# A change to a kernel

A Trainium2 kernel in raw Bass. Each change is traced through the code before it is run; then its result is given, and at the end why.

## The kernel

This version passes the check below. Parts that the changes do not touch are left out, as marked.

~~~python
from contextlib import ExitStack
import concourse.bass as bass
from concourse import mybir
ALU = mybir.AluOpType
ACT = mybir.ActivationFunctionType
AX = mybir.AxisListType
F32 = mybir.dt.float32
BF16 = mybir.dt.bfloat16
I32 = mybir.dt.int32
U32 = mybir.dt.uint32
LN_EPS = 1e-5
MASKED = -1e30
def loop_by(unroll, eng, count, step):
    rest = count % unroll
    for n in range(unroll + rest):
        step(n, n % unroll)
    with eng.Fori(1, count // unroll) as i:
        for n in range(rest, rest + unroll):
            step(unroll * i + n, n % unroll)
def fusion_program(nc, x, txt, ln1_g, ln1_b, w_patch, b_patch, ln2_g, ln2_b, cls_token, pos_emb,
                   w_attn, w_proj, gate_w, w1, b1, w2, b2, out):
    B, C, HH, _ = x.shape
    S, E = txt.shape[1:]
    PS = 16
    G = HH // PS
    T = 1 + G * G + S
    R = B * G
    PD = C * PS * PS
    PC = PD // 128
    EC = E // 128
    H, DK = 16, E // 16
    X, _, F = w1.shape
# ... lines 33 to 40 left out
    HG = 4
    NG = H // HG
    sorted_rows = nc.dram_tensor("sorted_rows", [NBLK * SLOT, ROW], F32)
    patch_rows = nc.dram_tensor("patch_rows", [R, G, E], F32)
    out_rows = out.rearrange("b t d -> (b t) d")
    with ExitStack() as ctx:
        def sb(name, shape, dt=F32):
            return ctx.enter_context(nc.sbuf_tensor(name, shape, dt))
        def sem(name):
            return ctx.enter_context(nc.semaphore(name))
# ... lines 51 to 54 left out
        def carver(room):
            taken = [0]
            def carve(width):
                taken[0] += width
                assert taken[0] <= room.shape[1]
                return room[:, taken[0] - width:taken[0]]
            return carve
        carve = carver(experts[:, X - 4:X - 1, :].rearrange("p e n -> p (e n)"))
        px = carve(C * PS * HH).rearrange("p (c n) -> p c n", c=C)[0:R]
        pxn = carve(2 * PD).rearrange("p (s n) -> p s n", s=2)[0:R]
        w_patch_sb = carve(PC * E).rearrange("p (c e) -> p c e", c=PC)
        w_nat = carve(4 * EC * E).rearrange("p (n e) -> p n e", n=4 * EC)
        b1_nat = carve(128)[0:X * FC]
        probs = experts[:, X - 1, 0:2 * H * T].rearrange("p (s h t) -> p s h t", s=2, h=H)[0:T]
        WORK = 7184
        work = sb("work", [128, WORK])
        carve = carver(work[:, :])
        pxT = carve(2 * PC * R).rearrange("p (s c r) -> p s c r", s=2, c=PC)
        pz = carve(2 * E).rearrange("p (s n) -> p s n", s=2)[0:R]
        b_patch_bc = carve(E)[0:R]
        ln2_g_bc = carve(E)[0:R]
        ln2_b_bc = carve(E)[0:R]
        pos_bc = carve(G * E).rearrange("p (w n) -> p w n", w=G)[0:R]
        cls_pos = carve(2 * E).rearrange("p (s n) -> p s n", s=2)[0:1]
        carve = carver(work[:, :])
# ... lines 80 to 87 stand in the diff
        x2 = carve(4 * E).rearrange("p (s n) -> p s n", s=2)[0:T]
        x2T = carve(EC * T).rearrange("p (k t) -> p k t", k=EC)
        carve = carver(work[:, :])
        hid = carve(2 * F).rearrange("p (s n) -> p s n", s=2)
        actT = carve(2 * F).rearrange("p (s c t) -> p s c t", s=2, c=FC)
        blk_out = carve(2 * E).rearrange("p (s n) -> p s n", s=2)
        blkT = carve(2 * E).rearrange("p (s c t) -> p s c t", s=2, c=EC)
        blk_in = carve(RING * ROW).rearrange("p (s n) -> p s n", s=RING)
        attn_w = sb("attn_w", [128, EC * 3 * E + EC * E])
        w_attnT = attn_w[:, 0:EC * 3 * E].rearrange("p (k n) -> p k n", k=EC)
        w_projT = attn_w[:, EC * 3 * E:].rearrange("p (k n) -> p k n", k=EC)
        b2_bc = attn_w[:, 0:X * E].rearrange("p (x e) -> p x e", x=X)
        gate_sb = sb("gate_sb", [128, EC, X])
        b1T = sb("b1T", [128, X * FC])
        ident = sb("ident", [128, 128])
        ident_bf = sb("ident_bf", [T, T], BF16)
# ... lines 104 to 112 stand in the diff
        px_six = sb("px_six", [R, G, C, 6])
        pz_six = sb("pz_six", [R, G, 6])
        pmv = sb("pmv", [R, G, 2])
        prs = sb("prs", [R, G, 2])
        zmv = sb("zmv", [R, G, 2])
        zrs = sb("zrs", [R, G, 2])
        six1 = sb("six1", [T, B, 6])
# ... lines 120 to 124 left out
        smax = sb("smax", [T, 2, H])
        rsum = sb("rsum", [T, H])
        logits = sb("logits", [T, B, X])
# ... lines 128 to 143 left out
        pos = sb("pos", [T, B], I32)
# ... lines 145 to 147 left out
        blk_ex = sb("blk_ex", [1, NBLK], I32)
        empty_row = sb("empty_row", [128, ROW])
        ones_f = sb("ones_f", [T, X])
        bank = [ctx.enter_context(nc.psum_tensor(f"bank{i}", [128, 512], F32)) for i in range(8)]
# ... lines 152 to 157 left out
        ld_tok = sem("ld_tok")
        ld_w = [sem(f"ld_w{e}") for e in range(X)]
        st_patch = [sem("st_patch0"), sem("st_patch1")]
        st_empty = sem("st_empty")
        st_rows = sem("st_rows")
        ld_blk = [sem(f"ld_blk{s}") for s in range(RING)]
        ld_b2 = sem("ld_b2")
# ... lines 165 to 172 stand in the diff
        px_rstd = sem("px_rstd")
        px_norm = sem("px_norm")
        px_T = sem("px_T")
        px_Tcopied = sem("px_Tcopied")
        pz_ps = sem("pz_ps")
        pz_biased = sem("pz_biased")
        pz_stats = sem("pz_stats")
# ... lines 180 to 188 left out
        wT_ps = sem("wT_ps")
        wT_copied = sem("wT_copied")
        ln1_chain = sem("ln1_chain")
        ln1_stats = sem("ln1_stats")
        ln1_pool = sem("ln1_pool")
        xn_scaled = sem("xn_scaled")
        xn_ready = sem("xn_ready")
# ... lines 196 to 202 stand in the diff
        max_done = sem("max_done")
        shifted = sem("shifted")
        exp_done = sem("exp_done")
        pT_ps = sem("pT_ps")
        pT_copied = sem("pT_copied")
        pv_ps = sem("pv_ps")
        rsum_done = sem("rsum_done")
        o_done = sem("o_done")
        oT_ps = sem("oT_ps")
        oT_copied = sem("oT_copied")
        proj_ps = sem("proj_ps")
        resid_done = sem("resid_done")
        ln2_chain = sem("ln2_chain")
        ln2_stats = sem("ln2_stats")
        ln2_pool = sem("ln2_pool")
        x2n_ready = sem("x2n_ready")
        x2_kept = sem("x2_kept")
        x2T_ps = sem("x2T_ps")
        x2T_copied = sem("x2T_copied")
        logit_ps = sem("logit_ps")
        logit_kept = sem("logit_kept")
# ... lines 224 to 231 left out
        blkT_ps = sem("blkT_ps")
        blkT_copied = sem("blkT_copied")
        hid_ps = sem("hid_ps")
        hid_copied = sem("hid_copied")
        hidT_ps = sem("hidT_ps")
        gelu_done = sem("gelu_done")
        y_ps = sem("y_ps")
# ... lines 239 to 262 stand in the diff
        @block.sync
        def _(sp):
            xv = x.rearrange("b c (h p) w -> c b h (p w)", p=PS)
            for c in range(C):
                sp.dma_start(px[:, c, :], xv[c]).then_inc(ld_x[c], 16)
            sp.dma_start(rows[T - S:T, :, RES:RES + E], txt.rearrange("b s e -> s b e")).then_inc(ld_txt, 16)
            sp.wait_ge(cls_done, 1)
            sp.dma_start(rows[0:1, :, RES:RES + E], cls_pos[:, 0:1, :].to_broadcast([1, B, E])).then_inc(ld_txt, 16)
            for w in range(G):
                sp.wait_ge(pz_done, w + 1)
                sp.dma_start(patch_rows[:, w, :], pz[:, w % 2, :]).then_inc(st_patch[w % 2], 16)
            for par in range(2):
                sp.wait_ge(st_patch[par], 8 * G)
            sp.dma_start(rows[1:1 + G * G, :, RES:RES + E],
# ... lines 277 to 281 left out
            sp.wait_ge(pT_ps, NG * B)
# ... lines 283 to 286 left out
            def load_block(k, slot):
                if not early(k, RING):
# ... lines 289 to 293 left out
        def _(pool):
            pool.memset(ident[:, :], 0.0).then_inc(pool_chain, 1)
            pool.memset(ident_bf[:, :], 0.0).then_inc(pool_chain, 1)
            pool.memset(mask_bf[:, :, :], 0.0).then_inc(pool_chain, 1)
            pool.memset(before[:, :], 1.0).then_inc(pool_chain, 1)
            pool.memset(ones_bf[:, :], 1.0).then_inc(pool_const, 1)
            pool.memset(ones_f[:, :], 1.0).then_inc(pool_const, 1)
# ... lines 301 to 307 stand in the diff
                               base=0, pattern=[[-1, T]], channel_multiplier=1).then_inc(pool_const, 1)
            pool.affine_select(out=mask_bf[:, :, :], in_=mask_bf[:, :, :], compare_op=ALU.is_ge, fill=MASKED,
# ... lines 310 to 316 stand in the diff
                      allow_small_or_imprecise_dtypes=True).then_inc(pool_const, 1)
            pool.iota(blk_no[:, :], pattern=[[1, NBLK]], base=0, channel_multiplier=0,
                      allow_small_or_imprecise_dtypes=True).then_inc(pool_const, 1)
            pool.iota(rows[:, :, TOK].bitcast(I32), pattern=[[T, B]], base=0, channel_multiplier=1)\
                .then_inc(pool_const, 1)
            pool.iota(empty_row[:, TOK:TOK + 1].bitcast(I32), pattern=[[0, 1]], base=NOBODY,
                      channel_multiplier=0).then_inc(pool_const, 1)
            pool.memset(rows[:, :, TOK + 1:ROW], 0.0).then_inc(pool_const, 1)
            pool.wait_ge(pool_const, 14)
            for k in range(NBLK):
                pool.dma_start(sorted_rows[k * SLOT:(k + 1) * SLOT, :], empty_row[:, :]).then_inc(st_empty, 16)
            def rstd(mv, rs, chain, base):
                n, m, _ = mv.shape
                pool.tensor_tensor(rs[:, :, 1], mv[:, :, 1], eps[0:n, 0:m], ALU.add).then_inc(chain, 1)
                pool.wait_ge(chain, base + 1)
                pool.tensor_tensor(rs[:, :, 0], rs[:, :, 1], minus_half[0:n, 0:m], ALU.pow).then_inc(chain, 1)
                pool.wait_ge(chain, base + 2)
                return pool.tensor_tensor(rs[:, :, 1], mv[:, :, 0], rs[:, :, 0], ALU.mult)
            pool.wait_ge(ld_patch, PATCH_LOADS)
            for w in range(G):
                ins = pool.tensor_tensor(pos_bc[:, w, :], pos_bc[:, w, :], ln2_b_bc, ALU.add)
            ins.then_inc(posb_done, 1)
            for w in range(G + 2):
                if w < G:
# ... lines 341 to 345 left out
            for par in range(2):
                pool.wait_ge(st_patch[par], 8 * G)
            pool.wait_ge(ld_txt, 32)
            pool.memset(v_aug[:, :, :, :], 1.0).then_inc(v_ones, 1)
            def ln1_rstd(n):
                g = slice(LN1_GROUPS[n].start, LN1_GROUPS[n].stop)
# ... lines 352 to 354 left out
            def normalise(n, par):
                pool.tensor_tensor(xn[:, par, :], rows[:, n, RES:RES + E],
                                   rs1[:, n, 0:1].to_broadcast([T, E]), ALU.mult).then_inc(xn_scaled, 1)
                pool.wait_ge(xn_scaled, n + 1)
                pool.tensor_tensor(xn[:, par, :], xn[:, par, :],
                                   rs1[:, n, 1:2].to_broadcast([T, E]), ALU.subtract).then_inc(xn_ready, 1)
            ln1_rstd(0)
# ... lines 362 to 371 stand in the diff
                    pool.wait_ge(ln2_pool, 4 * b + 3)
                    if not early(b, 2):
                        pool.wait_ge(x2T_ps, b - 1)
                    pool.tensor_tensor(x2[:, par, 0:E], x2[:, par, RES:RES + E],
                                       rs2[:, par, 0:1].to_broadcast([T, E]), ALU.mult).then_inc(ln2_pool, 1)
                    pool.wait_ge(ln2_pool, 4 * b + 4)
                    pool.tensor_tensor(x2[:, par, 0:E], x2[:, par, 0:E],
                                       rs2[:, par, 1:2].to_broadcast([T, E]), ALU.subtract).then_inc(x2n_ready, 1)
                    pool.wait_ge(x2n_ready, b + 1)
                    pool.tensor_copy(rows[:, b, 0:2 * E], x2[:, par, :]).then_inc(x2_kept, 1)
            attention_steps(pool, attention)
            pool.wait_ge(st_empty, 16 * NBLK)
            pool.wait_ge(x2_kept, B)
            pool.wait_ge(resid_done, B)
# ... lines 386 to 404 left out
        def _(act):
# ... lines 406 to 417 left out
            pos_v = pos_emb[0, 1:1 + G * G, :].rearrange("(a h w) e -> a h (w e)", a=1, w=G)
            act.dma_start(pos_bc.rearrange("r w e -> r (w e)"), pos_v.to_broadcast([B, G, G * E]))\
# ... lines 420 to 424 left out
            act.dma_start(gate_sb[:, :, :], gate_w.rearrange("(k p) x -> p k x", p=128)).then_inc(ld_const, 16)
            act.dma_start(b1_nat[:, :], b1.rearrange("x (c p) -> (x c) p", p=128)).then_inc(ld_const, 16)
            act.wait_ge(ld_patch, PATCH_LOADS)
            def patch_evict(w, par):
                act.wait_ge(px_T, w + 1)
                if not early(w, 2):
                    act.wait_ge(pz_ps, w - 1)
                for c in range(PC):
                    src = bank[2 * par + c // 3][:, (c % 3) * R:(c % 3 + 1) * R]
                    ins = act.activation(pxT[:, par, c, :], src, ACT.Identity,
                                         bias=pg[:, 1, c // 2, c % 2:c % 2 + 1],
                                         scale=pg[:, 0, c // 2, c % 2:c % 2 + 1])
                ins.then_inc(px_Tcopied, 1)
            loop_by(2, act, G, patch_evict)
            for n in range(3 * EC + EC):
                act.wait_ge(wT_ps, n + 1)
                dst = w_attnT[:, :, n * 128:(n + 1) * 128] if n < 3 * EC else \
                    w_projT[:, :, (n - 3 * EC) * 128:(n - 3 * EC + 1) * 128]
                act.activation(dst, bank[6][:, 0:EC * 128].rearrange("p (k n) -> p k n", k=EC),
# ... lines 444 to 459 stand in the diff
                        act.wait_ge(pv_ps, b)
# ... lines 461 to 481 stand in the diff
                        act.wait_ge(pv_ps, f - 1)
# ... lines 483 to 505 stand in the diff
            act.wait_ge(blk_ex_done, 1)
            def expert(k, par):
                e = act.value_load(blk_ex[0:1, bass.ds(k, 1)], min_val=0, max_val=X - 1)
                for c in range(FC):
                    if c % 4 == 0:
                        act.wait_ge(hidT_ps, 2 * k + c // 4 + 1)
                        if not early(k, 2):
                            act.wait_ge(y_ps, k - 1)
                    ins = act.activation(actT[:, par, c, :], bank[4 + c // 4][:, c % 4 * 128:(c % 4 + 1) * 128],
# ... lines 515 to 519 left out
        def _(pe):
            pe.wait_ge(pool_const, 7)
            def patch_T(w, par):
                pe.wait_ge(px_norm, w + 1)
                if not early(w, 2):
                    pe.wait_ge(px_Tcopied, w - 1)
                for c in range(PC):
                    ins = pe.transpose(bank[2 * par + c // 3][:, (c % 3) * R:(c % 3 + 1) * R],
                                       pxn[:, par, c * 128:(c + 1) * 128], ident[0:R, 0:R])
                ins.then_inc(px_T, 1)
            def patch_mm(w, par):
                pe.wait_ge(px_Tcopied, w + 1)
                if not early(w, 2):
                    pe.wait_ge(pz_biased, w - 1)
                for c in range(PC):
                    ins = pe.matmul(bank[4 + par][0:R, 0:E], pxT[:, par, c, :], w_patch_sb[:, c, :],
# ... lines 536 to 541 left out
            with pe.Fori(1, G // 2) as i:
# ... lines 543 to 546 left out
            patch_mm(G - 1, 1)
            for n in range(4 * EC):
# ... lines 549 to 551 left out
                    pe.wait_ge(wT_copied, n)
                for k in range(EC):
                    ins = pe.transpose(bank[6][:, k * 128:(k + 1) * 128],
                                       w_nat[:, n, k * 128:(k + 1) * 128], ident[:, :])
                ins.then_inc(wT_ps, 1)
            pe.wait_ge(wT_copied, 4 * EC)
# ... lines 558 to 589 stand in the diff
                                            xnT[:, par, k, :], start=(k == 0), stop=(k == EC - 1))
                    ins.then_inc(qk_ps, 1)
# ... lines 592 to 659 stand in the diff
            pe.matmul(bank[0][0:T, 0:B * X], before[:, :], picks, start=True, stop=False)
            for d in range(1, B):
                ins = pe.matmul(bank[0][0:T, d * X:B * X], ones_bf[:, :], picks[:, 0:(B - d) * X],
                                start=False, stop=(d == B - 1))
            pe.matmul(bank[1][0:T, 0:B * X], ones_bf[:, :], picks, start=True, stop=True).then_inc(rank_ps, 1)
            pe.wait_ge(blk_ex_done, 1)
            for e in range(X):
                pe.wait_ge(ld_w[e], 32)
            def block_T(k, slot):
                pe.wait_ge(ld_blk[slot], 16 // RING * (k - slot) + 16)
                if not early(k, 1):
                    pe.wait_ge(blkT_copied, k)
                for c in range(EC):
                    ins = pe.transpose(bank[6][:, c * 128:(c + 1) * 128],
                                       blk_in[:, slot, c * 128:(c + 1) * 128], ident[:, :])
                ins.then_inc(blkT_ps, 1)
            def hidden(k, par):
                e = pe.value_load(blk_ex[0:1, bass.ds(k, 1)], min_val=0, max_val=X - 1)
                pe.wait_ge(blkT_copied, k + 1)
                if not early(k, 2):
                    pe.wait_ge(hid_copied, 2 * (k - 1))
                for n in range(F // 512):
                    for c in range(EC):
                        ins = pe.matmul(bank[2 * par + n][:, :], blkT[:, par, c, :],
# ... lines 684 to 686 left out
            def hidden_T(k, par):
                for n in range(2):
                    pe.wait_ge(hid_copied, 2 * k + n + 1)
                    if not early(k, 1):
                        pe.wait_ge(gelu_done, 2 * k + n - 1)
                    for c in range(FC // 2):
                        ins = pe.transpose(bank[4 + n][:, c * 128:(c + 1) * 128],
                                           hid[:, par, (4 * n + c) * 128:(4 * n + c + 1) * 128], ident[:, :])
                    ins.then_inc(hidT_ps, 1)
            def down(k, par):
                e = pe.value_load(blk_ex[0:1, bass.ds(k, 1)], min_val=0, max_val=X - 1)
                if not early(k, 1):
                    pe.wait_ge(y_biased, k)
                for c in range(FC):
                    if c % 4 == 0:
                        pe.wait_ge(gelu_done, 2 * k + c // 4 + 1)
                    ins = pe.matmul(bank[7][:, 0:E], actT[:, par, c, :], w2_sb[:, bass.ds(e, 1), c, :],
# ... lines 704 to 712 left out
            block_T(0, 0)
            hidden(0, 0)
            block_T(1, 1)
            loop_by(RING, pe, NBLK - 2, turn)
            turn(NBLK - 2, 0, more=False)
            hidden_T(NBLK - 1, 1)
# ... lines 719 to 729 stand in the diff
            def patch_stats(w):
                for c in range(C):
                    if w == 0:
                        dve.wait_ge(ld_x[c], 16)
                    ins = dve.bn_stats(px_six[:, w, c, :], patches[:, c, w])
                ins.then_inc(p_chain, 1)
                dve.wait_ge(p_chain, w + 1)
                dve.bn_aggr(pmv[:, w, :], px_six[:, w, :, :]).then_inc(px_stats, 1)
            def patch_norm(w):
# ... lines 739 to 741 left out
                dve.tensor_scalar(pxn[:, w % 2, :].rearrange("r (c p q) -> r c p q", c=C, p=PS),
                                  patches[:, :, w], prs[:, w, 0:1], prs[:, w, 1:2],
                                  ALU.mult, ALU.subtract).then_inc(px_norm, 1)
            def proj_stats(w):
# ... lines 746 to 748 left out
                dve.tensor_tensor(pz[:, w % 2, :], bank[4 + w % 2][0:R, 0:E], b_patch_bc, ALU.add)\
                   .then_inc(pz_biased, 1)
                dve.wait_ge(pz_biased, w + 1)
# ... lines 752 to 754 left out
            def proj_norm(w):
                z = pz[:, w % 2, :]
                dve.wait_ge(pz_rstd, w + 1)
                dve.tensor_scalar(z, z, zrs[:, w, 0:1], zrs[:, w, 1:2], ALU.mult, ALU.subtract).then_inc(pz_chain, 1)
                dve.wait_ge(pz_chain, 3 * w + 2)
                dve.tensor_tensor(z, z, ln2_g_bc, ALU.mult).then_inc(pz_chain, 1)
# ... lines 761 to 764 left out
            for w in range(G + 2):
                if w + 1 < G:
                    patch_stats(w + 1)
                if w < G:
# ... lines 769 to 773 left out
            dve.wait_ge(ld_tok, 16)
            for n, entries in enumerate(LN1_GROUPS):
                for b in entries:
                    ins = dve.bn_stats(six1[:, b, :], rows[:, b, RES:RES + E])
                ins.then_inc(ln1_chain, 1)
                dve.wait_ge(ln1_chain, n + 1)
# ... lines 780 to 789 stand in the diff
                    if not early(b, 1):
                        dve.wait_ge(oT_ps, b)
                    dve.tensor_tensor(o_sb.rearrange("p (h d) -> p h d", h=H), ov[:, :, 0:DK],
# ... lines 793 to 809 stand in the diff
                    if not early(b, 2):
                        dve.wait_ge(x2_kept, b - 1)
# ... lines 812 to 824 stand in the diff
            steps = [0]
            def then(ins):
                steps[0] += 1
                ins.then_inc(r_chain, 1)
                dve.wait_ge(r_chain, steps[0])
            over_x = lambda v: v.unsqueeze(2).to_broadcast([T, B, X])
            over_b = lambda v: v.unsqueeze(1).to_broadcast([T, B, X])
            dve.wait_ge(logit_kept, B)
            then(dve.tensor_reduce(lmax[:, :], logits[:, :, :], AX.X, ALU.max))
            dve.tensor_tensor(lexp[:, :, :], logits[:, :, :], over_x(lmax[:, :]), ALU.subtract)\
               .then_inc(l_shifted, 1)
            then(dve.tensor_tensor(lkey[:, :, :], logits[:, :, :], over_x(lmax[:, :]), ALU.is_equal))
            then(dve.scalar_tensor_tensor(out=lkey[:, :, :], in0=lkey[:, :, :], scalar=float(-X),
                                          in1=over_b(expert_no[:, :]), op0=ALU.mult, op1=ALU.add))
            then(dve.tensor_reduce(lfirst[:, :], lkey[:, :, :], AX.X, ALU.min))
            then(dve.tensor_tensor(chosen[:, :, :], lkey[:, :, :], over_x(lfirst[:, :]), ALU.is_equal))
            dve.tensor_copy(chosen_bf[:, :, :], chosen[:, :, :]).then_inc(chosen_done, 1)
            dve.wait_ge(rank_ps, 1)
            then(dve.tensor_reduce(count[:, :], bank[1][0:T, 0:B * X].rearrange("p (b x) -> p x b", b=B),
                                   AX.X, ALU.add))
            then(dve.tensor_tensor(many[:, :, :], count[:, :].unsqueeze(2).to_broadcast([T, X, NFULL]),
                                   filled[:, :].unsqueeze(1).to_broadcast([T, X, NFULL]), ALU.is_gt))
            then(dve.tensor_reduce(nblk[:, :], many[:, :, :], AX.X, ALU.add))
            then(dve.tensor_tensor_scan(blk_end[:, :], ones_f[:, :], nblk[:, :], 0.0, ALU.mult, ALU.add))
            then(dve.tensor_tensor(start[:, :], blk_end[:, :], nblk[:, :], ALU.subtract))
            then(dve.tensor_scalar(start[:, :], start[:, :], float(SLOT), None, ALU.mult))
            then(dve.tensor_tensor(slot_of[:, :, :], bank[0][0:T, 0:B * X].rearrange("p (b x) -> p b x", b=B),
                                   over_b(start[:, :]), ALU.add))
            then(dve.tensor_tensor(slot_of[:, :, :], slot_of[:, :, :], chosen[:, :, :], ALU.mult))
            then(dve.tensor_reduce(pos_f[:, :], slot_of[:, :, :], AX.X, ALU.add))
            dve.tensor_copy(pos[:, :], pos_f[:, :]).then_inc(pos_done, 1)
            dve.wait_ge(l_exp, 1)
            then(dve.tensor_reduce(lsum[:, :], lexp[:, :, :], AX.X, ALU.add))
            dve.reciprocal(rows[:, :, WGT], lsum[:, :]).then_inc(weight_done, 1)
            then(dve.tensor_tensor(blk_cmp[:, :, :], blk_no[:, :].unsqueeze(2).to_broadcast([1, NBLK, X]),
                                   blk_end[0:1, :].unsqueeze(1).to_broadcast([1, NBLK, X]), ALU.is_ge))
            then(dve.tensor_reduce(blk_ex_f[:, :], blk_cmp[:, :, :], AX.X, ALU.add))
            dve.tensor_scalar(blk_ex[:, :], blk_ex_f[:, :], float(X - 1), None, ALU.min).then_inc(blk_ex_done, 1)
            dve.wait_ge(blk_ex_done, 1)
            dve.wait_ge(ld_b2, 16)
            def copy_block(k, par):
                dve.wait_ge(blkT_ps, k + 1)
                if not early(k, 2):
                    dve.wait_ge(hid_ps, 2 * (k - 1))
                dve.tensor_copy(blkT[:, par, :, :], bank[6][:, 0:E].rearrange("p (c t) -> p c t", c=EC))\
                   .then_inc(blkT_copied, 1)
            def copy_hidden(k, par):
                for n in range(2):
                    dve.wait_ge(hid_ps, 2 * k + n + 1)
                    if not early(k, 2):
                        dve.wait_ge(hidT_ps, 2 * (k - 2) + n + 1)
                    dve.tensor_copy(hid[:, par, n * 512:(n + 1) * 512], bank[2 * par + n][:, :])\
                       .then_inc(hid_copied, 1)
            def finish_block(k, slot):
# ... lines 879 to 882 left out
                if not early(k, 2):
                    dve.wait_ge(st_out[par], 8 * (k - par))
                dve.tensor_tensor(y, bank[7][:, 0:E], b2_bc[:, e, :], ALU.add).then_inc(y_biased, 1)
                dve.wait_ge(y_biased, k + 1)
                dve.wait_ge(ld_blk[slot], 16 // RING * (k - slot) + 16)
                dve.scalar_tensor_tensor(out=y, in0=y, scalar=blk_in[:, slot, WGT:WGT + 1],
                                         in1=blk_in[:, slot, RES:RES + E], op0=ALU.mult, op1=ALU.add)\
# ... lines 890 to 923 left out
~~~

## The check

Each version is built for the chip and then run in the instruction-level simulator with its race detector on. The run must end, and the outputs must be finite and agree with the reference within bounds. A version can fail by a data race, a semaphore race, a deadlock, NaN or inf, wrong values, a read of memory that it has not written, or a refusal by the build. The simulator fills memory that was never written with NaN and refuses most reads of bytes that still belong to an earlier tile.

## Change 1, to the kernel above

~~~diff
--- before.py
+++ after.py
@@ -80,8 +80,8 @@
         probsT = carve(H * T).rearrange("p (h t) -> p h t", h=H)[0:T]
         xn = carve(2 * E).rearrange("p (s n) -> p s n", s=2)[0:T]
         xnT = carve(2 * EC * T).rearrange("p (s k t) -> p s k t", s=2, k=EC)
-        qT = carve(2 * EC * T).rearrange("p (s k t) -> p s k t", s=2, k=EC)
-        kT_split = carve(2 * EC * 2 * T).rearrange("p (s k o t) -> p s k o t", s=2, k=EC, o=2)
+        qT = carve(EC * T).rearrange("p (k t) -> p k t", k=EC)
+        k_heads = carve(H * T).rearrange("p (k h t) -> p k h t", k=EC, h=H // EC)
         v_aug = carve(2 * H * (DK + 1)).rearrange("p (s h d) -> p s h d", s=2, h=H)[0:T]
         o_sb = carve(E)[0:T]
         oT = carve(EC * T).rearrange("p (k t) -> p k t", k=EC)
@@ -104,9 +104,7 @@
         mask_bf = sb("mask_bf", [T, HG, T], BF16)
         before = sb("before", [T, T], BF16)
         ones_bf = sb("ones_bf", [T, T], BF16)
-        part_no = sb("part_no", [128, 1], I32)
-        part_bit = sb("part_bit", [128, 1], I32)
-        parity_of = sb("parity_of", [128, 2])
+        head_of = sb("head_of", [128, H // EC])
         minus_half = sb("minus_half", [128, B])
         eps = sb("eps", [128, B])
         pg = sb("pg", [128, 2, C, PC // C])
@@ -165,8 +163,6 @@
         st_out = [sem("st_out0"), sem("st_out1")]
         pool_const = sem("pool_const")
         pool_chain = sem("pool_chain")
-        dve_const = sem("dve_const")
-        dve_chain = sem("dve_chain")
         cls_done = sem("cls_done")
         v_ones = sem("v_ones")
         px_stats = sem("px_stats")
@@ -196,7 +192,8 @@
         xnT_ps = sem("xnT_ps")
         xnT_copied = sem("xnT_copied")
         qk_ps = sem("qk_ps")
-        qk_copied = sem("qk_copied")
+        q_copied = sem("q_copied")
+        k_copied = sem("k_copied")
         v_ps = sem("v_ps")
         v_copied = sem("v_copied")
         scores_ps = sem("scores_ps")
@@ -239,24 +236,17 @@
         y_biased = sem("y_biased")
         blk_done = sem("blk_done")
         LN1_GROUPS = (range(0, 2), range(2, B))
-        def head_at(n):
-            g, j = n // HG, n % HG
-            return H // EC * (j // 2) + 2 * g + j % 2
         PATCH_LOADS = 16 * (PC // C + 2 * (PC // C) + 3 + 1)
         def attention_steps(eng, step):
-            def at(s, par):
-                if isinstance(s, int):
-                    step(s if s < B else None, s - 2 if 0 <= s - 2 < B else None,
-                         s - 3 if 0 <= s - 3 < B else None, par)
-                else:
-                    step(s, s - 2, s - 3, par)
             for s in range(4):
-                at(s, s % 2)
+                step(s, s % 2)
             with eng.Fori(2, B // 2 - 1) as i:
-                at(2 * i, 0)
-                at(2 * i + 1, 1)
+                step(2 * i, 0)
+                step(2 * i + 1, 1)
             for s in range(B - 2, B + 3):
-                at(s, s % 2)
+                step(s, s % 2)
+        def entry(n):
+            return n if not isinstance(n, int) or 0 <= n < B else None
         def early(index, least):
             return isinstance(index, int) and index < least
         block = ctx.enter_context(nc.Block())
@@ -301,7 +291,8 @@
             pool.memset(minus_half[:, :], -0.5)
             pool.memset(eps[:, :], LN_EPS).then_inc(pool_const, 1)
             pool.memset(empty_row[:, :], 0.0).then_inc(pool_chain, 1)
-            pool.wait_ge(pool_chain, 5)
+            pool.memset(head_of[:, :], 1.0).then_inc(pool_chain, 1)
+            pool.wait_ge(pool_chain, 6)
             pool.affine_select(out=ident[:, :], in_=ident[:, :], compare_op=ALU.not_equal, fill=1.0,
                                base=0, pattern=[[-1, 128]], channel_multiplier=1).then_inc(pool_const, 1)
             pool.affine_select(out=ident_bf[:, :], in_=ident_bf[:, :], compare_op=ALU.not_equal, fill=1.0,
@@ -310,7 +301,11 @@
                                base=0, pattern=[[0, HG], [-1, T]], channel_multiplier=1).then_inc(pool_const, 1)
             pool.affine_select(out=before[:, :], in_=before[:, :], compare_op=ALU.is_gt, fill=0.0,
                                base=0, pattern=[[1, T]], channel_multiplier=-1).then_inc(pool_const, 1)
-            pool.iota(part_no[:, :], pattern=[[0, 1]], base=0, channel_multiplier=1).then_inc(pool_const, 1)
+            pool.affine_select(out=head_of[:, :], in_=head_of[:, :], compare_op=ALU.is_ge, fill=0.0,
+                               base=0, pattern=[[-DK, H // EC]], channel_multiplier=1).then_inc(pool_chain, 1)
+            pool.wait_ge(pool_chain, 7)
+            pool.affine_select(out=head_of[:, :], in_=head_of[:, :], compare_op=ALU.is_ge, fill=0.0,
+                               base=DK - 1, pattern=[[DK, H // EC]], channel_multiplier=-1).then_inc(pool_const, 1)
             pool.iota(expert_no[:, :], pattern=[[1, X]], base=0, channel_multiplier=0,
                       allow_small_or_imprecise_dtypes=True).then_inc(pool_const, 1)
             pool.iota(filled[:, :], pattern=[[SLOT, NFULL]], base=0, channel_multiplier=0,
@@ -362,10 +357,11 @@
             normalise(0, 0)
             normalise(1, 1)
             ln1_rstd(1)
-            def attention(f, b, r, par):
-                if f is not None and not early(f, 1) and not (isinstance(f, int) and f + 1 >= B):
-                    pool.wait_ge(xnT_ps, f)
-                    normalise(f + 1, 1 - par)
+            def attention(s, par):
+                ahead, b = entry(s + 2), entry(s - 2)
+                if ahead is not None:
+                    pool.wait_ge(xnT_ps, s + 1)
+                    normalise(ahead, par)
                 if b is not None:
                     pool.wait_ge(ln2_stats, b + 1)
                     rstd(mv2[:, par:par + 1, :], rs2[:, par:par + 1, :], ln2_pool, 4 * b).then_inc(ln2_pool, 1)
@@ -444,16 +440,17 @@
                                ACT.Copy).then_inc(wT_copied, 1)
             act.wait_ge(wT_ps, 4 * EC + 1)
             act.activation(b1T[:, :], bank[6][:, 0:X * FC], ACT.Copy).then_inc(wT_copied, 1)
-            act.wait_ge(dve_const, 1)
             act.wait_ge(v_ones, 1)
-            def attention(f, b, r, par):
+            def copy_xnT(n, par):
+                act.wait_ge(xnT_ps, n + 1)
+                if not early(n, 2):
+                    act.wait_ge(v_ps, n - 1)
+                act.activation(xnT[:, par, :, :], bank[7][:, 0:EC * T].rearrange("p (k t) -> p k t", k=EC),
+                               ACT.Copy).then_inc(xnT_copied, 1)
+            copy_xnT(0, 0)
+            def attention(s, par):
+                n, f, e, b, r = entry(s + 1), entry(s), entry(s - 1), entry(s - 2), entry(s - 3)
                 A, BB = bank[0], bank[1]
-                if f is not None:
-                    act.wait_ge(xnT_ps, f + 1)
-                    if not early(f, 2):
-                        act.wait_ge(v_ps, f - 1)
-                    act.activation(xnT[:, par, :, :], A[:, 0:EC * T].rearrange("p (k t) -> p k t", k=EC),
-                                   ACT.Copy).then_inc(xnT_copied, 1)
                 def copy_pT(g):
                     act.wait_ge(pT_ps, NG * b + g + 1)
                     if g == 0 and not early(b, 1):
@@ -461,21 +458,33 @@
                     act.activation(probsT[:, HG * g:HG * (g + 1), :],
                                    bank[6 + g % 2][0:T, 0:HG * T].rearrange("p (h t) -> p h t", h=HG),
                                    ACT.Copy).then_inc(pT_copied, 1)
+                def exponentiate(g):
+                    act.wait_ge(shifted, NG * e + g + 1)
+                    p = probs[:, 1 - par, HG * g:HG * (g + 1), :]
+                    act.activation(p, p, ACT.Exp, scale=float(DK) ** -0.5).then_inc(exp_done, 1)
                 if b is not None:
                     copy_pT(0)
                     copy_pT(1)
                 if f is not None:
                     act.wait_ge(qk_ps, f + 1)
-                    if not early(f, 2):
-                        act.wait_ge(scores_ps, NG * (f - 1))
-                    qk = A[:, 0:2 * EC * T].rearrange("p (n k t) -> p n k t", n=2, k=EC)
-                    act.activation(qT[:, par, :, :], qk[:, 0], ACT.Copy)
-                    act.activation(kT_split[:, par, :, 0, :], qk[:, 1], ACT.Copy, scale=parity_of[:, 0:1])
-                    act.activation(kT_split[:, par, :, 1, :], qk[:, 1], ACT.Copy, scale=parity_of[:, 1:2])\
-                       .then_inc(qk_copied, 1)
+                    if not early(f, 1):
+                        act.wait_ge(scores_ps, NG * f)
+                    act.activation(qT[:, :, :], A[:, 0:EC * T].rearrange("p (k t) -> p k t", k=EC),
+                                   ACT.Copy).then_inc(q_copied, 1)
                 if b is not None:
                     copy_pT(2)
                     copy_pT(3)
+                if e is not None:
+                    exponentiate(0)
+                    exponentiate(1)
+                if n is not None:
+                    copy_xnT(n, 1 - par)
+                if r is not None:
+                    act.wait_ge(x2T_ps, r + 1)
+                    if not early(r, 1):
+                        act.wait_ge(logit_ps, r)
+                    act.activation(x2T[:, :, :], A[:, 0:EC * T].rearrange("p (k t) -> p k t", k=EC),
+                                   ACT.Copy).then_inc(x2T_copied, 1)
                 if f is not None:
                     act.wait_ge(v_ps, f + 1)
                     if not early(f, 2):
@@ -483,23 +492,16 @@
                     act.activation(v_aug[:, par, :, 0:DK],
                                    BB[0:T, 0:E].rearrange("p (h d) -> p h d", h=H), ACT.Copy)\
                        .then_inc(v_copied, 1)
+                if e is not None:
+                    exponentiate(2)
                 if b is not None:
                     act.wait_ge(oT_ps, b + 1)
                     if not early(b, 1):
                         act.wait_ge(proj_ps, b)
                     act.activation(oT[:, :, :], BB[:, 0:EC * T].rearrange("p (k t) -> p k t", k=EC),
                                    ACT.Copy).then_inc(oT_copied, 1)
-                if r is not None:
-                    act.wait_ge(x2T_ps, r + 1)
-                    if not early(r, 1):
-                        act.wait_ge(logit_ps, r)
-                    act.activation(x2T[:, :, :], A[:, 0:EC * T].rearrange("p (k t) -> p k t", k=EC),
-                                   ACT.Copy).then_inc(x2T_copied, 1)
-                if f is not None:
-                    for g in range(NG):
-                        act.wait_ge(shifted, NG * f + g + 1)
-                        p = probs[:, par, HG * g:HG * (g + 1), :]
-                        act.activation(p, p, ACT.Exp, scale=float(DK) ** -0.5).then_inc(exp_done, 1)
+                if e is not None:
+                    exponentiate(3)
             attention_steps(act, attention)
             act.wait_ge(l_shifted, 1)
             act.activation(lexp[:, :, :], lexp[:, :, :], ACT.Exp).then_inc(l_exp, 1)
@@ -558,32 +560,50 @@
             pe.wait_ge(ld_const, 32)
             pe.transpose(bank[6][:, 0:X * FC], b1_nat[:, :], ident[0:X * FC, 0:X * FC]).then_inc(wT_ps, 1)
             pe.wait_ge(wT_copied, 4 * EC + 1)
-            def attention(f, b, r, par):
+            def norm_T(n, par):
+                pe.wait_ge(xn_ready, n + 1)
+                for k in range(EC):
+                    ins = pe.transpose(bank[7][:, k * T:(k + 1) * T], xn[:, par, k * 128:(k + 1) * 128],
+                                       ident[0:T, 0:T])
+                ins.then_inc(xnT_ps, 1)
+            norm_T(0, 0)
+            pe.wait_ge(px_Tcopied, G)
+            pe.wait_ge(pz_biased, G)
+            def attention(s, par):
+                n, f, b, r = entry(s + 1), entry(s), entry(s - 2), entry(s - 3)
                 A, BB = bank[0], bank[1]
                 def probs_T(g):
                     pe.wait_ge(exp_done, NG * b + g + 1)
-                    if not (early(b, 1) and g < 2):
+                    if g >= 2:
                         pe.wait_ge(pT_copied, NG * b + g - 1)
+                    elif g == 1 and f is not None:
+                        pe.wait_ge(xnT_copied, f + 1)
+                    elif g == 0 and not early(b, 1):
+                        pe.wait_ge(o_done, b)
                     for j in range(HG):
                         ins = pe.transpose(bank[6 + g % 2][0:T, j * T:(j + 1) * T],
                                            probs[:, par, HG * g + j, :], ident[0:T, 0:T])
                     ins.then_inc(pT_ps, 1)
-                if f is not None:
-                    pe.wait_ge(xn_ready, f + 1)
-                    if early(f, 1):
-                        pe.wait_ge(px_Tcopied, G)
-                        pe.wait_ge(pz_biased, G)
-                    if not early(f, 4):
-                        pe.wait_ge(logit_kept, f - 3)
-                    for k in range(EC):
-                        ins = pe.transpose(A[:, k * T:(k + 1) * T], xn[:, par, k * 128:(k + 1) * 128],
-                                           ident[0:T, 0:T])
-                    ins.then_inc(xnT_ps, 1)
+                def weighted_v(g):
+                    for h in range(HG * g, HG * (g + 1)):
+                        ins = pe.matmul(bank[6][0:T, h * (DK + 1):(h + 1) * (DK + 1)], probsT[:, h, :],
+                                        v_aug[:, par, h, :], start=True, stop=True)
+                    if g == NG - 1:
+                        ins.then_inc(pv_ps, 1)
+                def scores(g):
+                    c, h = HG * g // (H // EC), HG * g % (H // EC)
+                    pe.matmul(bank[2 + g][0:T, 0:HG * T], qT[:, c, :],
+                              k_heads[:, c, h:h + HG, :].rearrange("p h t -> p (h t)"),
+                              start=False, stop=True).then_inc(scores_ps, 1)
                 if b is not None:
                     probs_T(0)
                     probs_T(1)
                 if f is not None:
                     pe.wait_ge(xnT_copied, f + 1)
+                    if not early(f, 4):
+                        pe.wait_ge(x2T_copied, f - 3)
+                    elif f >= 1:
+                        pe.wait_ge(k_copied, f)
                     for m in range(2 * EC):
                         for k in range(EC):
                             ins = pe.matmul(A[:, m * T:(m + 1) * T], w_attnT[:, k, m * 128:(m + 1) * 128],
@@ -592,68 +612,75 @@
                 if b is not None:
                     probs_T(2)
                     probs_T(3)
-                    pe.wait_ge(pT_copied, NG * (b + 1))
-                    pe.wait_ge(v_copied, b + 1)
-                    if f is not None:
-                        pe.wait_ge(qk_copied, f + 1)
-                    else:
-                        pe.wait_ge(logit_kept, b - 1)
-                    for n in range(H):
-                        h = head_at(n)
-                        ins = pe.matmul(A[0:T, h * (DK + 1):(h + 1) * (DK + 1)], probsT[:, n, :],
-                                        v_aug[:, par, h, :], start=True, stop=True)
-                    ins.then_inc(pv_ps, 1)
                 if f is not None:
                     if not early(f, 3):
                         pe.wait_ge(resid_done, f - 2)
+                    elif f >= 1:
+                        pe.wait_ge(v_copied, f)
+                    if not early(f, 4):
+                        pe.wait_ge(logit_kept, f - 3)
                     for k in range(EC):
                         ins = pe.matmul(BB[0:T, 0:E], xnT[:, par, k, :], w_attnT[:, k, 2 * E:3 * E],
                                         start=(k == 0), stop=(k == EC - 1))
                     ins.then_inc(v_ps, 1)
-                    pe.wait_ge(qk_copied, f + 1)
                     for g in range(NG):
                         if not early(f, 1):
                             pe.wait_ge(shifted, NG * (f - 1) + g + 1)
                         pe.matmul(bank[2 + g][0:T, 0:HG * T], ident_bf[:, :],
                                   mask_bf[:, :, :].rearrange("p h t -> p (h t)"), start=True, stop=False)
-                    for c in range(EC):
-                        for g in range(NG):
-                            ins = pe.matmul(bank[2 + g][0:T, 2 * c * T:2 * (c + 1) * T],
-                                            qT[32 * g:32 * g + 32, par, c, :],
-                                            kT_split[32 * g:32 * g + 32, par, c, :, :].rearrange("p o t -> p (o t)"),
-                                            start=False, stop=(c == EC - 1))
-                            if c == EC - 1:
-                                ins.then_inc(scores_ps, 1)
+                if b is not None:
+                    pe.wait_ge(pT_copied, NG * (b + 1))
+                    pe.wait_ge(v_copied, b + 1)
+                    weighted_v(0)
+                    weighted_v(1)
+                if n is not None:
+                    norm_T(n, 1 - par)
+                if b is not None:
+                    weighted_v(2)
+                    weighted_v(3)
+                if f is not None:
+                    pe.wait_ge(q_copied, f + 1)
+                    pe.wait_ge(k_copied, f + 1)
+                if r is not None:
+                    pe.wait_ge(x2n_ready, r + 1)
+                    if f is None:
+                        pe.wait_ge(x2T_copied, r)
+                    for k in range(EC):
+                        ins = pe.transpose(A[:, k * T:(k + 1) * T], x2[:, 1 - par, k * 128:(k + 1) * 128],
+                                           ident[0:T, 0:T])
+                    ins.then_inc(x2T_ps, 1)
+                if f is not None:
+                    for g in range(NG - 1):
+                        scores(g)
                 if b is not None:
                     pe.wait_ge(o_done, b + 1)
                     if f is not None:
                         pe.wait_ge(v_copied, f + 1)
                     else:
                         pe.wait_ge(resid_done, b)
+                        pe.wait_ge(logit_kept, b - 1)
                     for k in range(EC):
                         ins = pe.transpose(BB[:, k * T:(k + 1) * T], o_sb[:, k * 128:(k + 1) * 128],
                                            ident[0:T, 0:T])
                     ins.then_inc(oT_ps, 1)
+                if f is not None:
+                    scores(NG - 1)
+                if b is not None:
+                    pe.wait_ge(oT_copied, b + 1)
                 if r is not None:
-                    pe.wait_ge(x2n_ready, r + 1)
+                    pe.wait_ge(x2T_copied, r + 1)
                     if b is None:
                         pe.wait_ge(logit_kept, r)
+                        pe.wait_ge(resid_done, B)
                     for k in range(EC):
-                        ins = pe.transpose(A[:, k * T:(k + 1) * T], x2[:, 1 - par, k * 128:(k + 1) * 128],
-                                           ident[0:T, 0:T])
-                    ins.then_inc(x2T_ps, 1)
-                if b is not None:
-                    pe.wait_ge(oT_copied, b + 1)
+                        ins = pe.matmul(BB[0:T, E:E + X], x2T[:, k, :], gate_sb[:, k, :],
+                                        start=(k == 0), stop=(k == EC - 1))
+                    ins.then_inc(logit_ps, 1)
+                if b is not None:
                     for k in range(EC):
                         ins = pe.matmul(BB[0:T, 0:E], oT[:, k, :], w_projT[:, k, :],
                                         start=(k == 0), stop=(k == EC - 1))
                     ins.then_inc(proj_ps, 1)
-                if r is not None:
-                    pe.wait_ge(x2T_copied, r + 1)
-                    for k in range(EC):
-                        ins = pe.matmul(A[0:T, 0:X], x2T[:, k, :], gate_sb[:, k, :],
-                                        start=(k == 0), stop=(k == EC - 1))
-                    ins.then_inc(logit_ps, 1)
             attention_steps(pe, attention)
             pe.wait_ge(chosen_done, 1)
             picks = chosen_bf[:, :, :].rearrange("p b x -> p (b x)")
@@ -719,11 +746,6 @@
             down(NBLK - 1, 1)
         @block.vector
         def _(dve):
-            dve.wait_ge(pool_const, 14)
-            dve.tensor_scalar(part_bit[:, :], part_no[:, :], DK, None, ALU.bitwise_and).then_inc(dve_chain, 1)
-            dve.wait_ge(dve_chain, 1)
-            dve.tensor_scalar(parity_of[:, 0:1], part_bit[:, :], 0.0, None, ALU.is_equal)
-            dve.tensor_scalar(parity_of[:, 1:2], part_bit[:, :], 0.0, None, ALU.is_gt).then_inc(dve_const, 1)
             dve.wait_ge(ld_cls, 32)
             dve.tensor_tensor(cls_pos[:, 0, :], cls_pos[:, 0, :], cls_pos[:, 1, :], ALU.add).then_inc(cls_done, 1)
             patches = px.rearrange("r c (p w q) -> r c w p q", p=PS, w=G)
@@ -780,10 +802,21 @@
                 for b in entries:
                     ins = dve.bn_aggr(mv1[:, b, :], six1[:, b, :])
                 ins.then_inc(ln1_stats, 1)
-            def attention(f, b, r, par):
+            dve.wait_ge(pool_const, 14)
+            def attention(s, par):
+                f, b, r = entry(s), entry(s - 2), entry(s - 3)
                 A, BB = bank[0], bank[1]
-                if b is not None:
-                    ov = A[0:T, 0:H * (DK + 1)].rearrange("p (h d) -> p h d", h=H)
+                if f is not None:
+                    dve.wait_ge(q_copied, f + 1)
+                    if not early(f, 1):
+                        dve.wait_ge(scores_ps, NG * f)
+                    for c in range(EC):
+                        k_c = A[:, (EC + c) * T:(EC + c + 1) * T]
+                        ins = dve.tensor_tensor(k_heads[:, c, :, :], k_c.unsqueeze(1).to_broadcast([128, H // EC, T]),
+                                                head_of[:, :].unsqueeze(2).to_broadcast([128, H // EC, T]), ALU.mult)
+                    ins.then_inc(k_copied, 1)
+                if b is not None:
+                    ov = bank[6][0:T, 0:H * (DK + 1)].rearrange("p (h d) -> p h d", h=H)
                     dve.wait_ge(pv_ps, b + 1)
                     dve.reciprocal(rsum[:, :], ov[:, :, DK]).then_inc(rsum_done, 1)
                     dve.wait_ge(rsum_done, b + 1)
@@ -793,17 +826,21 @@
                                       rsum[:, :].unsqueeze(2).to_broadcast([T, H, DK]), ALU.mult)\
                        .then_inc(o_done, 1)
                 if f is not None:
-                    for g in range(NG):
-                        sv = bank[2 + g][0:T, 0:HG * T].rearrange("p (h t) -> p h t", h=HG)
-                        mx = smax[:, par, HG * g:HG * (g + 1)]
-                        dve.wait_ge(scores_ps, NG * f + g + 1)
-                        dve.tensor_reduce(mx, sv, AX.X, ALU.max).then_inc(max_done, 1)
-                        dve.wait_ge(max_done, NG * f + g + 1)
-                        if not early(f, 2):
-                            dve.wait_ge(pT_ps, NG * (f - 2) + g + 1)
-                        dve.tensor_tensor(probs[:, par, HG * g:HG * (g + 1), :], sv,
-                                          mx.unsqueeze(2).to_broadcast([T, HG, T]), ALU.subtract)\
-                           .then_inc(shifted, 1)
+                    for g in range(NG + 1):
+                        if g < NG:
+                            dve.wait_ge(scores_ps, NG * f + g + 1)
+                            dve.tensor_reduce(smax[:, par, HG * g:HG * (g + 1)],
+                                              bank[2 + g][0:T, 0:HG * T].rearrange("p (h t) -> p h t", h=HG),
+                                              AX.X, ALU.max).then_inc(max_done, 1)
+                        if g >= 1:
+                            heads = slice(HG * (g - 1), HG * g)
+                            dve.wait_ge(max_done, NG * f + g)
+                            if g == 1 and not early(f, 2):
+                                dve.wait_ge(pT_ps, NG * (f - 1))
+                            dve.tensor_tensor(probs[:, par, heads, :],
+                                              bank[1 + g][0:T, 0:HG * T].rearrange("p (h t) -> p h t", h=HG),
+                                              smax[:, par, heads].unsqueeze(2).to_broadcast([T, HG, T]),
+                                              ALU.subtract).then_inc(shifted, 1)
                 if b is not None:
                     res = x2[:, par, RES:RES + E]
                     dve.wait_ge(proj_ps, b + 1)
@@ -812,13 +849,10 @@
                     dve.tensor_tensor(res, BB[0:T, 0:E], rows[:, b, RES:RES + E], ALU.add).then_inc(resid_done, 1)
                     dve.wait_ge(resid_done, b + 1)
                     dve.bn_stats(six2[:, par, :], res).then_inc(ln2_chain, 1)
+                    dve.wait_ge(ln2_chain, b + 1)
                 if r is not None:
                     dve.wait_ge(logit_ps, r + 1)
-                    if b is not None:
-                        dve.wait_ge(ln2_chain, b + 1)
-                    dve.tensor_copy(logits[:, r, :], A[0:T, 0:X]).then_inc(logit_kept, 1)
-                elif b is not None:
-                    dve.wait_ge(ln2_chain, b + 1)
+                    dve.tensor_copy(logits[:, r, :], BB[0:T, E:E + X]).then_inc(logit_kept, 1)
                 if b is not None:
                     dve.bn_aggr(mv2[:, par, :], six2[:, par, :]).then_inc(ln2_stats, 1)
             attention_steps(dve, attention)
~~~

### Trace

1. Hunks in order.
 - Carve: `qT` single-buffered, `kT_split` replaced by `k_heads` [128, k, h, t], both in `work`.
 - Tiles: `part_no`, `part_bit`, `parity_of` go; `head_of` [128, H//EC] comes.
 - Semaphores: `dve_const`, `dve_chain`, `qk_copied` go; `q_copied`, `k_copied` come.
 - Helpers: `head_at` goes, `entry` comes, `step` takes `(s, par)`.
 - Pool: builds `head_of`; `attention` normalises entry s+2.
 - ACT: `copy_xnT` from bank 7, q copy from bank 0, Exp one step later, x2T copy moved.
 - PE: `norm_T` to bank 7, pv to bank 6, logits to bank 1 columns E:E+X, scores with K=128.
 - DVE: k expansion, pipelined softmax, pv from bank 6, logits from bank 1, later `pool_const` wait.

2. Sizes. `32 * g` partitions held two heads, so DK=16, E=256, EC=2, H//EC=8. The attention carve grows from 36T+2336 to 42T+2336 columns against 7184 (if RES=E). T hangs on the input shapes, which are not printed; it fits up to T=115. The line deciding T is left out, so no refusal follows.

3. `head_of`. Chain increments: ident, ident_bf, mask_bf, before, empty_row, head_of = 6, matching `pool.wait_ge(pool_chain, 6)`. The first select makes 7 and is waited on before the second. Kept values satisfy p-16h>=0 and 15-p+16h>=0, that is 16h<=p<=16h+15, the head's rows. `pool_const`: 3 memsets, ident 4, ident_bf 5, mask 6, before 7, head_of 8 (where part_no was), then up to 14. The PE's wait of 7 still covers ident to before. DVE waits 14 before `def attention`, ahead of the first use of `head_of`, and also of `expert_no`, `filled`, `blk_no`.

4. Did the removed `act.wait_ge(dve_const, 1)` order anything else? It guarded `parity_of`, which is gone. The overlay of `work` on patch buffers is covered by `v_ones`: pool raises it after both `st_patch` waits and `ld_txt` 32, and ACT waits on it before `copy_xnT(0, 0)`. DVE's `k_heads` follows `q_copied`, hence also `v_ones`. Closed.

5. Loop ranges. Fori runs s=4..B-3, where s+2<=B-1 and s-3>=1, so every symbolic entry is real. The tail is s=B-2..B+2: n stops at B-1 (s=B-2), e ends at s=B, b at s=B+1, r at s=B+2. All B entries get each stage.

6. `xn` and `xnT`. Pool at s waits `xnT_ps` s+1, meaning norm_T(s) has read slot s%2, then writes s+2 there. Norm_T(s) was issued in PE step s-1, so no cycle. `copy_xnT(n)` waits `v_ps` n-1, so V of n-2, last reader of that slot, is done. At s=0, n=1 is early and goes to slot 1, unused.

7. Bank 7. norm_T(0): patch work used banks 0 to 5 and weight transposes bank 6, so it is free. At s=0,1 PE waits `xnT_copied` f+1 before QK, ahead of norm_T(n). At s>=2 norm_T follows `pT_copied` NG*(b+1). Next step's probs_T(1) waits `xnT_copied` f+1. At s=B, f is None and there is no wait; the last norm_T was at s=B-2, cleared at s=B-1, and probs_T(3) of b-1 was cleared by `pT_copied` NG*b. Closed.

8. Bank 6. probs_T(0) at b>=1 waits `o_done` b; probs_T(2) waits `pT_copied` NG*b+1; weighted_v waits all four copies; DVE reads after `pv_ps` b+1. At b=0 `wT_copied` 4*EC+1 clears it. 16*17=272 columns fit the bank. Each matmul there is a complete group; the Trainium skill's PSUM page says `first_mm` clears bits and not data, so earlier heads survive.

9. Bank 0. QK at f=1..3 waits `k_copied` f; at f>=4 `x2T_copied` f-3, the transpose of r=f-4 in step f-1. ACT copies q, then DVE waits `q_copied` f+1 before reading k, so the two readers cannot collide. x2T transposes wait both `q_copied` and `k_copied` f+1. With f None they wait `x2T_copied` r, which at s=B is B-3 entries, exactly those before. f=0 is covered by `px_Tcopied` G.

10. Bank 1, the suspicious one, now shared by V, oT, logits and proj. Step s=f: V waits `resid_done` f-2 (proj of f-3) and, at f>=4, `logit_kept` f-3 (r=f-4). oT waits `v_copied` f+1. Logits and proj come after `oT_copied` b+1. DVE touches logits only after `proj_ps` and the residual add, so it never reads while PE writes. Proj's first matmul clears the logits' bits, but logits are finished and the data stays. At s=B, oT waits `resid_done` B-2 and `logit_kept` B-3, matching the previous step. At s=B+2, `logit_kept` B-1 and `resid_done` B. f=1 and f=2 wait `v_copied`. Closed.

11. `qT`, `k_heads`. ACT and DVE both wait `scores_ps` NG*f before overwriting, so all previous scores have read them. The expansion has one PSUM input and one SBUF input, legal for VectorE per the PSUM page. scores(g): g=1 gives c=0, h=4; g=2 gives c=1, h=0; heads are natural, so `probsT[:, h]` and `v_aug[:, par, h]` match without `head_at`. Rows outside a head are zero, so K=128 gives the per-head product. The mask matmul starts each bank 2+g after `shifted` NG*(f-1)+g+1; the score then adds.

12. Softmax. Loop g=0..4: reduce g, then subtract g-1 from `bank[1 + g]`, which is bank 2+(g-1), after `max_done` NG*f+g. `probs[par]` is overwritten after `pT_ps` NG*(f-1), all transposes of f-2, issued earlier in this PE step. Exp of e uses slot 1-par, and probs_T of b=s-2 waits the `exp_done` of step s-1.

13. Deadlock, middle step s=6 (b=4, e=5, r=3). ACT: pT(0,1) of 4, q of 6, pT(2,3), exp 5 (DVE step 5), xnT 7, x2T 3, v 6, exp, oT 4, exp. PE: probs_T 0,1; QK; probs_T 2,3; V; masks; weighted_v 0,1; norm_T 7; weighted_v 2,3; x2T 3; scores 0..2; oT; score 3; logits; proj. x2T 3 needs pool's `x2n_ready` 4 from DVE step 5. Score 3 needs `v_copied` and `o_done`, neither waiting on DVE's softmax of 6: DVE does o before it. `pv_ps` 5 for the v copy comes after V but needs, of the other engines' step 6, only pT copies issued earlier in ACT. No cycle.

14. After the loop, `chosen_done` follows `logit_kept` B, so banks 0 and 1 are free for the rank matmuls. Each new semaphore has one incrementing engine.

15. Weighing: no fault was found. The riskiest new access is the logits' place in bank 1 beside proj, closed by `pe.wait_ge(logit_kept, f - 3)` before V and by DVE's `proj_ps` wait. Residual doubt is T and the left-out waits. The forecast is a pass.

Verdict before the run: it passes the check (chance of passing: 86 in 100).

### Result

The version passed the check.

## Why change 1 passed

A near version failed with a data race:

~~~text
PsumBankConflict: PSUM bank conflict (core 0): PE WRITE(bank1) and the earlier Activation READ(bank1) both use PSUM bank 1, partitions 0-31, and nothing orders them: the earlier instruction is Activation instruction #65 and engine PE is only synchronized with Activation instructions through #64.
Prior Instruction I-731 : ACT Activation wait:S[v_ps]>=1 out=[dt.float32@work_set+4844:[[7184, 114], [17, 16], [1, 16]]] in=[dt.float32@bank1_set:[[512, 114], [1, 256]], 0, 1, 0] func=ActivationFunctionType.Copy  update:S[v_copied]++1
[cut]
~~~

From that version to this one:

~~~diff
--- before.py
+++ after.py
@@ -603,4 +603,6 @@
                     if not early(f, 4):
                         pe.wait_ge(x2T_copied, f - 3)
+                    elif f >= 1:
+                        pe.wait_ge(k_copied, f)
                     for m in range(2 * EC):
                         for k in range(EC):
@@ -614,4 +616,6 @@
                     if not early(f, 3):
                         pe.wait_ge(resid_done, f - 2)
+                    elif f >= 1:
+                        pe.wait_ge(v_copied, f)
                     if not early(f, 4):
                         pe.wait_ge(logit_kept, f - 3)
~~~

Bank 1 is where the version could most easily have broken. In step f, ACT's last read of V is the copy `act.activation(v_aug[:, par, :, 0:DK], BB[0:T, 0:E]...)` with `.then_inc(v_copied, 1)`. PE's next V there is V of f+1; from step 2 on, oT of entry b is written between them, after `pe.wait_ge(v_copied, f + 1)`.

From f=3 on, `pe.wait_ge(resid_done, f - 2)` orders it: that residual add follows the projection of entry f-3, issued in the preceding step after `pe.wait_ge(v_copied, f + 1)` and the oT round trip. For f=1 and 2 no entry b was in the preceding step, so nothing of that kind ran. At f=1 only `elif f >= 1: pe.wait_ge(v_copied, f)` holds PE back.

The near version lacks it. Its message names an ACT read of `bank1` with `wait:S[v_ps]>=1` and `update:S[v_copied]++1`, the copy of V of entry 0, against a PE write of bank 1. By the printed order that write is V of entry 1, PE's next write of bank 1; the part of the message shown does not print the PE instruction.

The old code needed no such line: scores of f came after `pe.wait_ge(qk_copied, f + 1)` in the same step, but V relied on `xnT_copied` f+1, which ACT issued after the previous step's V copy. Now `copy_xnT(n, 1 - par)` precedes the V copy. The rule comes from the message and from the Trainium skill's PSUM page: two engines on one bank and quadrant must be ordered.

On a chip. No chip run of this version is shown, and a pass in the simulator leaves that open.

The trace in hindsight. Step 10 decided it, with "f=1 and f=2 wait `v_copied`", the very line the near version lacks.

Step 3's "3 memsets, ident 4" holds: the printed increments before the selects are `ones_bf`, `ones_f` and `eps`, and 14 is reached at the `rows` memset. Step 13's "PE: probs_T 0,1; QK" order matches the code. Step 2's 42T+2336 fits at T=114, which the message's 114 partitions give: 7124 of 7184.

Step 2 is false in "The line deciding T is left out": `T = 1 + G * G + S` is printed, and only the input shapes are not. It left T open and assumed RES=E; the message settles T. The pass settles the left-out waits for this simulator run only.

To carry over. When a copy out of a PSUM bank is moved later in an engine's order, check the first trips of the pipeline separately: a wait on a later stage may order the bank's next write only once that stage has started.
